# A change to a kernel

A Trainium2 kernel in raw Bass. Each change is traced through the code before it is run; then its result is given, and at the end why.

## The inputs

From the reference program:

~~~python
kernel_name = 'mk_vit_tower_d1_tok_img4096_r4_139fcb'
~~~

The reference program's inputs, by name, type and shape:

~~~text
x: float32 [16, 128, 64, 2]
L0_tok_log_dt: float32 [128]
L0_tok_B: float32 [128, 64, 2]
L0_tok_inv_A_real: float32 [128, 64]
L0_tok_A_imag: float32 [128, 64]
L0_attn_wq: float32 [1024, 1024]
L0_attn_wk: float32 [1024, 1024]
L0_attn_wv: float32 [1024, 1024]
L0_attn_wo: float32 [1024, 1024]
L0_ffn_qweight_t: int8 [1024, 1024]
L0_ffn_wscale: float32 [1024]
L0_ffn_bias: float32 [1024]
~~~

## The kernel

This version passes the check below. Parts that the changes do not touch are left out, as marked.

~~~python
from contextlib import ExitStack
import concourse.bass as bass
from concourse import mybir
F32 = mybir.dt.float32
F16 = mybir.dt.float16
BF16 = mybir.dt.bfloat16
I32 = mybir.dt.int32
I8 = mybir.dt.int8
ALU = mybir.AluOpType
ACT = mybir.ActivationFunctionType
AX_X = mybir.AxisListType.X
P = 128
TWO_PI = 6.283185307179586
LOG2E = 1.4426950408889634
LN2_HI, LN2_LO = 0.693145751953125, 1.42860682030941723e-06
PI2_HI, PI2_MID, PI2_LO = 6.28125, 0.0019350051879882812, 3.0199159819567e-07
ROUND = 12582912.0
SIN_SCALE = 6.2831850
EPS = 1e-5
ROOT_STEPS = 6
MASKED = -1e30
X_SCALE = 256.0
W_TOP = 16384.0
P_SCALE = 16384.0
V_SHIFT = 2.0 ** -11
C_IDENT, C_MASK, C_COS, C_SIN, C_QUARTER, C_QBIAS, C_POWER, C_EPS, C_3HALVES, C_STEP, C_COLS = (
    0, 128, 256, 257, 258, 259, 260, 261, 262, 263, 391)
def fused(eng, chain, out, in0, scalar, in1, op0, op1, between=None):
    between = out if between is None else between
    chain(eng.tensor_scalar(between, in0, scalar, None, op0))
    chain(eng.tensor_tensor(out, between, in1, op1))
# ... lines 32 to 44 left out
def vit_block(nc, x, log_dt, B, inv_A_real, A_imag, wq, wk, wv, wo, w8, wscale, bias, consts, out):
    NB, H, N, _ = x.shape
    L = out.shape[2]
    NA = L // P
    HALF = L // 2
    HEADS, HD = 32, 32
    WAVES = HEADS // 4
    HC = 8
    NCH = H // HC
    assert (NB * NA, H, 2 * N, HEADS * HD) == (P, P, P, L)
    k_dram = nc.dram_tensor("k_dram", (NB * NA, H, P), F32, kind="Internal").ap()
    with ExitStack() as ctx:
        def sb(name, shape, dt=F32, c=ctx):
            return c.enter_context(nc.sbuf_tensor(name, shape, dt))
        def sem(name):
            return ctx.enter_context(nc.semaphore(name))
        cst = sb("cst", [P, C_STEP])
        ident = cst[:, C_IDENT:C_IDENT + P]
# ... lines 63 to 76 left out
        def part_of(space, start, *dims):
            size = 1
            for d in dims:
                size *= d
            t = space[:, start:start + size]
            names = "abcd"[:len(dims)]
            if len(dims) > 1:
                t = t.rearrange(f"p ({' '.join(names)}) -> p {' '.join(names)}", **{c: d for c, d in zip(names[1:], dims[1:])})
            return t, start + size
# ... lines 86 to 91 left out
        def tile_in(m, j):
            return w_in[m % 2][j]
        def tile_arrived(eng, m, j):
            eng.wait_ge(tile_in(m, j), 16 * (m // 2 + 1))
        TURNS = 2 * NA
        def turn_of(g):
            m, t = divmod(g, TURNS)
            return m, t // NA, t % NA
        def weights_turned(pe, bank, tiles, g):
            m, hf, k = turn_of(g)
            if k == 0:
                for j in range(4 * hf, 4 * hf + 4):
                    tile_arrived(pe, m, j)
            for j in range(4):
                last = pe.transpose(bank[:, j], tiles[4 * hf + j][:, k * P:(k + 1) * P], ident)
            last.then_inc(wt_full, 1)
        def weights_high(act, bank, g):
            m, hf, k = turn_of(g)
            act.wait_ge(wt_full, g + 1)
            act.activation(wh[:, m, k, hf * HALF:(hf + 1) * HALF], bank.rearrange("p j c -> p (j c)"),
                           ACT.Copy, scale=wscl[:, m:m + 1]).then_inc(wt_high, 1)
        def weights_low(dve, bank, g):
            m, hf, k = turn_of(g)
            dve.wait_ge(wt_high, g + 1)
            dve.scalar_tensor_tensor(out=wl[:, m, k, hf * HALF:(hf + 1) * HALF],
                                     in0=bank.rearrange("p j c -> p (j c)"), scalar=wscl[:, m:m + 1],
                                     in1=wh[:, m, k, hf * HALF:(hf + 1) * HALF],
                                     op0=ALU.mult, op1=ALU.subtract).then_inc(wt_taken, 1)
        def tile_largest(dve, m, mx, tile, j):
            tile_arrived(dve, m, j)
            return dve.tensor_reduce(mx[:, j:j + 1], tile, AX_X, ALU.max, apply_absolute_value=True)
        def tiles_largest(dve, m, top, mx):
            dve.tensor_reduce(top, mx, AX_X, ALU.max).then_inc(max_rdy, 1)
        def over_partitions(pool, m, allmx, top):
            pool.wait_ge(max_rdy, m + 1)
            pool.partition_all_reduce(allmx, top, P, bass.bass_isa.ReduceOp.max).then_inc(all_rdy, 1)
        def power(dve, chain, m, allmx):
            dve.wait_ge(all_rdy, m + 1)
            chain(dve.tensor_scalar(allmx, allmx, 1e-30, None, ALU.max))
            chain(dve.tensor_scalar(allmx.bitcast(I32), allmx.bitcast(I32), 0x7F800000, None, ALU.bitwise_and))
            chain(dve.reciprocal(wscl[:, m:m + 1], allmx))
            chain(dve.tensor_scalar(unscale[:, m:m + 1], allmx, 1.0 / W_TOP, None, ALU.mult))
            dve.tensor_scalar(wscl[:, m:m + 1], wscl[:, m:m + 1], W_TOP, None, ALU.mult).then_inc(scale_rdy, 1)
            dve.wait_ge(scale_rdy, m + 1)
        with ExitStack() as s12:
            def tb(name, shape, dt=F32, c=s12):
                return c.enter_context(nc.sbuf_tensor(name, shape, dt))
# ... lines 139 to 146 left out
            NT = 2 + 2 * NA + 2 * NB
            groups = [(g, g + 4) for g in range(0, 2 * NB, 4)] + [(2 * NB, 2 * NB + 2)]
            groups += [(g, g + 4) for g in range(2 * NB + 2, NT, 4)]
            X_GROUPS = 2 * NB // 4
            with ExitStack() as s1:
# ... lines 152 to 156 left out
                WB = 4
# ... lines 158 to 169 left out
                def tile(m, j):
                    return tiles1[j // 4][:, j % 4] if m == 1 else nat[:, j]
                xd, _ = part_of(wh[:, 1].rearrange("p k n -> p (k n)").bitcast(F32), 0, 2, NB, N, 2)
                ps_t = s1.enter_context(nc.psum_tensor("ps_t", [P, 4, 4, P], F32))
                ps_w = s1.enter_context(nc.psum_tensor("ps_w", [P, WB, 4, P], F32))
                def source(t):
                    if t < 2 * NB:
                        both_rows = xd[:, t // NB, t % NB]
                    elif t < 2 * NB + 2:
                        both_rows = fr[:, t - 2 * NB]
                    else:
                        t -= 2 * NB + 2
                        both_rows = uw[:, t // NA, t % NA]
                    return both_rows.rearrange("p n r -> p (n r)")
                block = s1.enter_context(nc.Block())
                @block.sync
                def _(sp):
                    sp.dma_start(ex[:, 0, N:N + 1], log_dt.rearrange("(h o) -> h o", o=1)).then_inc(params_in, 16)
                    sp.dma_start(ex[:, 0, 0:N], inv_A_real).then_inc(params_in, 16)
                    sp.dma_start(par[:, 0], A_imag).then_inc(params_in, 16)
                    sp.dma_start(par[:, 1:3].rearrange("p r n -> p (r n)"),
# ... lines 191 to 203 left out
                    def chain(ins):
                        n[0] += 1
                        ins.then_inc(chain_s, 1)
                        pool.wait_ge(chain_s, n[0])
                    def s(i):
                        return w1[:, i, :]
# ... lines 210 to 271 left out
                    def chain(ins):
                        n[0] += 1
                        ins.then_inc(chain_w, 1)
                        dve.wait_ge(chain_w, n[0])
                    def largest(m, part=range(NA)):
                        for j in part:
                            last = tile_largest(dve, m, mx[:, m], tile(m, j), j)
                        if NA - 1 in part:
                            chain(last)
                            tiles_largest(dve, m, tops[:, m:m + 1], mx[:, m])
                    def scale(m):
                        power(dve, chain, m, allmxs[:, m:m + 1])
                    def low(m, part=range(TURNS)):
                        for t in part:
                            g = TURNS * m + t
                            weights_low(dve, ps_w[:, g % WB], g)
# ... lines 288 to 324 left out
                    def into_rows(g):
                        a, b = groups[g]
                        act.wait_ge(tr_full, g + 1)
                        act.activation(rows[:, a:b], ps_t[:, g % 4, 0:b - a], ACT.Copy).then_inc(tr_taken, 1)
                    def matrix_high(m):
                        act.wait_ge(scale_rdy, m + 1)
                        for g in range(TURNS * m, TURNS * (m + 1)):
                            weights_high(act, ps_w[:, g % WB], g)
# ... lines 333 to 350 left out
                    def row_group(g):
                        a, b = groups[g]
                        if g >= 4:
                            pe.wait_ge(tr_taken, g - 3)
                        for t in range(a, b):
                            last = pe.transpose(ps_t[:, g % 4, t - a], source(t), ident)
                        last.then_inc(tr_full, 1)
# ... lines 358 to 371 left out
            with ExitStack() as s2:
# ... lines 373 to 379 left out
                GP = HC // 4
                QUAD = 4
# ... lines 382 to 389 left out
                ANGS, AHEAD = 7, 5
# ... lines 391 to 393 left out
                ps_k = s2.enter_context(nc.psum_tensor("ps_k", [P, 8, 4, P], F32))
                def mag(q):
                    return mags[:, q % QUAD] if q % (2 * QUAD) < QUAD else mags2[:, q % QUAD]
                def ang(q):
                    q %= ANGS
                    return angs[:, q] if q < 4 else angs2[:, q - 4]
                def hs(q):
                    return slice(q * HC, (q + 1) * HC)
                block = s2.enter_context(nc.Block())
                @block.sync
                def _(sp):
                    sp.dma_start(steps, consts[:, C_STEP:C_COLS]).then_inc(step_in, 16)
                    for g in range(H // 4):
                        sp.wait_ge(k_taken, g + 1)
                        sp.dma_start(k_dram[:, 4 * g:4 * g + 4, :], kst[:, g % 2]).then_inc(k_stored[g % 2], 16)
                    for slot_stored in k_stored:
                        sp.wait_ge(slot_stored, 16 * (H // 8))
                @block.gpsimd
                def _(pool):
                    pool.wait_ge(step_in, 16)
                    def turns(q):
                        if q >= ANGS:
                            pool.wait_ge(f2_rdy, q - ANGS + 1)
                        pool.tensor_tensor(ang(q), steps.unsqueeze(1).to_broadcast([P, HC, P]),
                                           frac_row[:, hs(q)].unsqueeze(2).to_broadcast([P, HC, P]),
                                           ALU.mult).then_inc(turn_rdy, 1)
# ... lines 420 to 430 left out
                def _(dve):
                    def angles(q):
                        dve.wait_ge(turn_rdy, q + 1)
                        if q >= 1:
                            dve.wait_ge(ang_rdy, q)
                        a = ang(q)
                        dve.tensor_scalar(rnd, a, quarter, ROUND, ALU.add, ALU.add).then_inc(rnd_rdy, 1)
                        dve.wait_ge(rnd_rdy, q + 1)
                        dve.scalar_tensor_tensor(out=a, in0=rnd, scalar=ROUND, in1=a,
                                                 op0=ALU.subtract, op1=ALU.subtract).then_inc(ang_rdy, 1)
                    def first(q):
                        if q >= 2:
                            dve.wait_ge(k_full, (q - 1) * GP)
                        dve.tensor_tensor(f1a[:, q % 2], xr_rows[:, :, hs(q)].rearrange("p c h -> p h c").unsqueeze(3).to_broadcast([P, HC, NB, NA]),
                                          u_rows[:, :, hs(q)].rearrange("p a h -> p h a").unsqueeze(2).to_broadcast([P, HC, NB, NA]),
                                          ALU.mult).then_inc(f1a_rdy, 1)
                    def second(q):
                        dve.wait_ge(sin_rdy, q + 1)
                        dve.wait_ge(mag_rdy, q + 1)
                        dve.tensor_tensor(mag(q), mag(q), ang(q), ALU.mult).then_inc(f2_rdy, 1)
# ... lines 451 to 458 left out
                def _(act):
                    def magnitudes(q):
                        if q >= 2 * QUAD:
                            act.wait_ge(k_full, (q - 2 * QUAD + 1) * GP)
                        for h in range(HC):
                            last = act.activation(mag(q)[:, h], steps, ACT.Exp, scale=decay_row[:, q * HC + h:q * HC + h + 1])
                        last.then_inc(mag_rdy, 1)
                    def sines(q):
                        act.wait_ge(ang_rdy, q + 1)
                        act.activation(ang(q), ang(q), ACT.Sin, scale=-SIN_SCALE, bias=quarter_bias).then_inc(sin_rdy, 1)
                    def evacuate(q):
                        for g in range(q * GP, (q + 1) * GP):
                            act.wait_ge(k_full, g + 1)
                            if g >= 2:
                                act.wait_ge(k_stored[g % 2], 16 * (g // 2))
                            act.activation(kst[:, g % 2], ps_k[:, g % 8], ACT.Copy).then_inc(k_taken, 1)
                    act.wait_ge(step_in, 16)
                    for q in range(QUAD):
# ... lines 477 to 508 left out
        qr, kr = sb("qr", [P, L]), sb("kr", [P, L])
        qt, kt = sb("qt", [P, 2, NA, P], F16), sb("kt", [P, 2, NA, P], F16)
        vh = sb("vh", [P, HEADS, HD + 1], F16)
        vl = sb("vl", [P, HEADS, HD], F16)
        pr = sb("pr", [P, 2, 4, P])
        pt = sb("pt", [P, 2, 2, 4, P], F16)
        o = sb("o", [P, HEADS, HD])
        ot = sb("ot", [P, 2, NA, P], F16)
        q8 = ot[:, 0].bitcast(BF16)
        q8t = ot[:, 1].bitcast(BF16)
        wsc, bia = sb("wsc", [P, L]), sb("bia", [P, L])
        negmax = sb("negmax", [P, 2, 4])
        rden = sb("rden", [P, 2, 4])
# ... lines 522 to 524 left out
        pj = ctx.enter_context(nc.psum_tensor("pj", [P, 2, HALF], F32))
        sc = ctx.enter_context(nc.psum_tensor("sc", [P, 2, 4, P], F32))
        ptp = ctx.enter_context(nc.psum_tensor("ptp", [P, 2, 4, P], F32))
        ops = ctx.enter_context(nc.psum_tensor("ops", [P, 2, 4, P], F32))
# ... lines 529 to 534 left out
        x_rdy, x_full, x_high, x_low = sem("x_rdy"), sem("x_full"), sem("x_high"), sem("x_low")
        q_full, q_sin, q_rot = sem("q_full"), sem("q_sin"), sem("q_rot")
        k_full3, k_sin, k_rot = sem("k_full3"), sem("k_sin"), sem("k_rot")
        v_full, v_high, v_low = sem("v_full"), sem("v_high"), sem("v_low")
        qt_full, qt_high, qt_low = sem("qt_full"), sem("qt_high"), sem("qt_low")
        kt_full, kt_high, kt_low = sem("kt_full"), sem("kt_high"), sem("kt_low")
        s_full, max_taken, p_rdy = sem("s_full"), sem("max_taken"), sem("p_rdy")
        pt_full, pt_high, pt_low = sem("pt_full"), sem("pt_high"), sem("pt_low")
        pv_full, o_normed = sem("pv_full"), sem("o_normed")
        o_full, o_high, o_low = sem("o_full"), sem("o_high"), sem("o_low")
        op_full, op_taken = sem("op_full"), sem("op_taken")
        x2_rdy, hbias_rdy, q8_rdy = sem("x2_rdy"), sem("hbias_rdy"), sem("q8_rdy")
        q8_full, q8_taken = sem("q8_full"), sem("q8_taken")
        f_full, f_taken, out_rdy = sem("f_full"), sem("f_taken"), sem("out_rdy")
        def need(eng, s, value):
            if not isinstance(value, int) or value > 0:
                eng.wait_ge(s, value)
        def head(w, j):
            return 16 * (w // 4) + 4 * j + w % 4
        def hs_(t, hf):
            return t[:, hf * HALF:(hf + 1) * HALF]
        k_rows = k_dram.rearrange("(c a) h s -> c h a s", a=NA)
        def batch_of(ap, b):
            return ap[b] if isinstance(b, int) else ap[bass.ds(b, 1)].rearrange("o h a s -> (o h) a s")
        def out_of(b):
            return out[b] if isinstance(b, int) else out[bass.ds(b, 1)].rearrange("o h l -> (o h) l")
# ... lines 561 to 564 left out
        O_TURNS = range(3 * TURNS, 4 * TURNS)
        o_mx, o_top, o_all = rden[:].rearrange("p w j -> p (w j)"), negmax[:, 0, 0:1], negmax[:, 1, 0:1]
        def turns_after(n):
            return O_TURNS[5 * (n - 2):5 * (n - 1)] if n >= 2 else ()
        def o_bank(g):
            return (ops, sc)[g // 2 % 2][:, g % 2]
        block = ctx.enter_context(nc.Block())
        @block.sync
        def _(sp):
            def load_kernel(b):
                need(sp, x_full, 2 * b)
                sp.dma_start(kl[:].rearrange("p (a s) -> p a s", s=P), batch_of(k_rows, b)).then_inc(kl_in, 16)
            def load_residual(b):
                need(sp, stored, 16 * b)
                sp.dma_start(hb[:].rearrange("p (a s) -> p a s", s=P), batch_of(k_rows, b)).then_inc(h_in, 16)
            def store(b):
                sp.wait_ge(out_rdy, b + 1)
                sp.dma_start(out_of(b), hb[:]).then_inc(stored, 16)
            load_kernel(0)
            for j in range(NA):
                sp.dma_start(wo_tiles[j], wo[j * P:(j + 1) * P, :]).then_inc(tile_in(3, j), 16)
            load_kernel(1)
            sp.wait_ge(wt_full, 4 * TURNS)
            for n, words in enumerate(w8_words):
                sp.dma_start(words, w8.rearrange("(k p) n -> p k n", p=P)[:, 4 * n:4 * n + 4]).then_inc(w8_in, 16)
            sp.dma_start(wsc[:], wscale.rearrange("(o n) -> o n", o=1).to_broadcast([P, L])).then_inc(rows_in, 16)
            sp.dma_start(bia[:], bias.rearrange("(o n) -> o n", o=1).to_broadcast([P, L])).then_inc(rows_in, 16)
            def iteration(i, prev=True, after=True):
                if after:
                    load_kernel(i + 2)
                if prev:
                    store(i - 1)
                load_residual(i)
            sp.wait_ge(w8_rdy, 1)
            iteration(0, prev=False)
            with sp.Fori(1, NB - 2) as i:
                iteration(i)
            iteration(NB - 2, after=False)
            iteration(NB - 1, after=False)
            store(NB - 1)
            sp.wait_ge(stored, 16 * NB)
        @block.gpsimd
        def _(pool):
            def add_bias(b):
                pool.wait_ge(x2_rdy, b + 1)
                pool.tensor_tensor(hb[:], hb[:], bia[:], ALU.add).then_inc(hbias_rdy, 1)
            def inverse_root(b, which):
                pool.wait_ge(stats_rdy[which], b + 1)
                variance, root, half, poly = (st[:, which, c:c + 1] for c in (13, 16, 17, 18))
                linked = pch_of(b, which)
                todo = ((variance, variance, eps, ALU.add), (root, variance, minus_half, ALU.pow),
                        (half, variance, minus_half, ALU.mult), (poly, root, root, ALU.mult),
                        (poly, poly, half, ALU.mult), (poly, poly, three_halves, ALU.add))
                assert len(todo) == ROOT_STEPS
                for n, step in enumerate(todo):
                    pool.tensor_tensor(*step).then_inc(pch, 1)
                    pool.wait_ge(pch, linked + n + 1)
                pool.tensor_tensor(st[:, which, 19:20], root, poly, ALU.mult).then_inc(root_rdy[which], 1)
            def pch_of(b, which):
                if which:
                    return ROOT_STEPS * (min(b + 3, NB) + b) if isinstance(b, int) else ROOT_STEPS * (2 * b + 3)
                return ROOT_STEPS * b if isinstance(b, int) and b < 2 else ROOT_STEPS * (2 * b - 2)
            inverse_root(0, 0)
            over_partitions(pool, 3, o_all, o_top)
            inverse_root(1, 0)
            pool.wait_ge(w8_in, 32)
            for n, words in enumerate(w8_words):
                pool.tensor_copy(wf[:, 4 * n:4 * n + 4].rearrange("p k n -> p (k n)"),
                                 words.rearrange("p k c -> p (k c)").bitcast(I8)).then_inc(w8_rdy, 1)
            pool.wait_ge(rows_in, 32)
            def iteration(i, prev=True, after=True):
                if prev:
                    inverse_root(i - 1, 1)
                    add_bias(i - 1)
                if after:
                    inverse_root(i + 2, 0)
            iteration(0, prev=False)
            with pool.Fori(1, NB - 2) as i:
                iteration(i)
            iteration(NB - 2, after=False)
# ... lines 645 to 648 left out
        def _(dve):
            def statistics(b, which, src):
                for hf in range(2):
                    last = dve.bn_stats(st[:, which, 6 * hf:6 * hf + 6], hs_(src, hf))
                last.then_inc((sum1, sum2)[which], 1)
                dve.wait_ge((sum1, sum2)[which], b + 1)
                dve.memset(st[:, which, 15:16], 0.0)
                dve.bn_aggr(st[:, which, 12:14], st[:, which, 0:12]).then_inc(stats_rdy[which], 1)
            def normed(b, which, dst, src):
                dve.wait_ge(root_rdy[which], b + 1)
                return dve.tensor_scalar(dst, src, st[:, which, 12:13], st[:, which, 19:20], ALU.subtract, ALU.mult)
            def kernel_statistics(b):
                dve.wait_ge(kl_in, 16 * (b + 1))
                statistics(b, 0, kl)
            def kernel_normed(b):
                normed(b, 0, kl[:], kl[:]).then_inc(x_rdy, 1)
            def residual_statistics(b):
                dve.wait_ge(op_taken, 2 * b + 2)
                statistics(b, 1, hb)
            def residual_normed(b):
                normed(b, 1, tmp[:], hb[:]).then_inc(x2_rdy, 1)
            def linked(ins, count):
                ins.then_inc(dch, 1)
                dve.wait_ge(dch, count)
            def row_largest(b):
                dve.wait_ge(x2_rdy, b + 1)
                linked(dve.tensor_reduce(quant[:, 0:1], tmp[:], AX_X, ALU.max, apply_absolute_value=True), 5 * b + 1)
            def quantise(b):
                linked(dve.tensor_scalar(quant[:, 1:2], quant[:, 0:1], 1.0 / 127.0, None, ALU.mult), 5 * b + 2)
                linked(dve.tensor_scalar(quant[:, 2:3], quant[:, 1:2], 1e-12, None, ALU.max), 5 * b + 3)
                linked(dve.reciprocal(quant[:, 2:3], quant[:, 2:3]), 5 * b + 4)
                dve.tensor_scalar(tmp[:], tmp[:], quant[:, 2:3], ROUND, ALU.mult, ALU.add).then_inc(dch, 1)
            def rounded(b):
                dve.wait_ge(dch, 5 * b + 5)
                dve.tensor_scalar(q8.rearrange("p k t -> p (k t)"), tmp[:], ROUND, None, ALU.subtract).then_inc(q8_rdy, 1)
            def low_part(b, hf, bank, high_done, psum_scale, high, low, done):
                dve.wait_ge(high_done, 2 * b + hf + 1)
                ks = slice(4 * hf, 4 * hf + 4)
                dve.scalar_tensor_tensor(out=low[:, ks], in0=bank[:, hf], scalar=psum_scale,
                                         in1=high[:, ks], op0=ALU.mult, op1=ALU.subtract).then_inc(done, 1)
            def values_low(b, hf):
                dve.wait_ge(v_high, 2 * b + hf + 1)
                hh = slice(16 * hf, 16 * hf + 16)
                dve.scalar_tensor_tensor(out=vl[:, hh], in0=pj[:, hf].rearrange("p (j d) -> p j d", d=HD), scalar=V_SHIFT / X_SCALE,
                                         in1=vh[:, hh, 0:HD], op0=ALU.mult, op1=ALU.subtract).then_inc(v_low, 1)
            def probabilities_low(i, w):
                dve.wait_ge(pt_high, WAVES * i + w + 1)
                dve.scalar_tensor_tensor(out=pt[:, w % 2, 1], in0=ptp[:, w % 2], scalar=P_SCALE, in1=pt[:, w % 2, 0],
                                         op0=ALU.mult, op1=ALU.subtract).then_inc(pt_low, 1)
            def rotate(b, hf, sin_done, c, dst, done):
                dve.wait_ge(sin_done, 2 * b + hf + 1)
                s3, t3, d3 = (a.rearrange("p (m r) -> p m r", r=2) for a in (pj[:, hf], sinp[:], hs_(dst, hf)))
                dve.scalar_tensor_tensor(out=d3[:, :, 0], in0=s3[:, :, 0], scalar=c, in1=t3[:, :, 1],
                                         op0=ALU.mult, op1=ALU.subtract)
                dve.scalar_tensor_tensor(out=d3[:, :, 1], in0=s3[:, :, 1], scalar=c, in1=t3[:, :, 0],
                                         op0=ALU.mult, op1=ALU.add).then_inc(done, 1)
            def add_mask(i, w):
                dve.wait_ge(s_full, WAVES * i + w + 1)
                s4 = sc[:, w % 2]
                dve.tensor_tensor(s4, s4, mask.unsqueeze(1).to_broadcast([P, 4, P]), ALU.add).then_inc(masked, 1)
            def maxima(i, w):
                dve.wait_ge(masked, WAVES * i + w + 1)
                dve.tensor_reduce(negmax[:, w % 2], sc[:, w % 2], AX_X, ALU.max, negate=True).then_inc(max_taken, 1)
            def normalise(i, w):
                dve.wait_ge(pv_full, WAVES * i + w + 1)
                res = ops[:, w % 2].rearrange("p k t -> p (k t)")[:, 0:4 * (HD + 1)].rearrange("p (j d) -> p j d", d=HD + 1)
                dve.reciprocal(rden[:, w % 2], res[:, :, HD]).then_inc(den_rdy, 1)
                dve.wait_ge(den_rdy, WAVES * i + w + 1)
                dve.tensor_tensor(o[:, head(w, 0):head(w, 3) + 1:4], res[:, :, 0:HD],
                                  rden[:, w % 2].unsqueeze(2).to_broadcast([P, 4, HD]), ALU.mult).then_inc(o_normed, 1)
            def ffn_out(b, hf):
                dve.wait_ge(f_full, 2 * b + hf + 1)
                dve.scalar_tensor_tensor(out=hs_(tmp, hf), in0=pj[:, hf], scalar=quant[:, 1:2], in1=hs_(wsc, hf),
                                         op0=ALU.mult, op1=ALU.mult).then_inc(f_taken, 1)
                dve.wait_ge(f_taken, 2 * b + hf + 1)
                if hf == 0:
                    dve.wait_ge(hbias_rdy, b + 1)
                last = dve.tensor_tensor(hs_(hb, hf), hs_(hb, hf), hs_(tmp, hf), ALU.add)
                if hf == 1:
                    last.then_inc(out_rdy, 1)
            def residual(b, hf):
                if hf == 0:
                    dve.wait_ge(h_in, 16 * (b + 1))
                dve.wait_ge(op_full, 2 * b + hf + 1)
                dve.scalar_tensor_tensor(out=hs_(hb, hf), in0=pj[:, hf], scalar=coef[:, 4:5], in1=hs_(hb, hf),
                                         op0=ALU.mult, op1=ALU.add).then_inc(op_taken, 1)
            for m, sc_ in ((0, HD ** -0.5 / X_SCALE), (1, 1.0 / X_SCALE)):
                for r, t in enumerate((cosine, sine)):
# ... lines 737 to 751 left out
            def chain(ins):
                steps_done[0] += 1
                ins.then_inc(chain_o, 1)
                dve.wait_ge(chain_o, steps_done[0])
# ... lines 756 to 779 left out
                    low_part(b, hf, *parts)
            dve.wait_ge(rows_in, 32)
            def iteration(i, prev=True, nxt=True, after=True):
                for step in range(WAVES + 2):
                    if step < WAVES:
                        add_mask(i, step)
                    if nxt and 1 <= step <= WAVES:
                        probabilities_low(i, step - 1)
                    if step < WAVES:
                        maxima(i, step)
                    if not nxt and 1 <= step <= WAVES:
                        probabilities_low(i, step - 1)
                    if step >= 2:
                        normalise(i, step - 2)
                    if prev:
                        if step == 0:
                            residual_statistics(i - 1)
                        if step == 1:
                            residual_normed(i - 1)
                        if step == 2:
                            row_largest(i - 1)
                        if step == 5:
                            quantise(i - 1)
                        if step == 7:
                            rounded(i - 1)
                    if nxt and step == 8:
                        values_low(i + 1, 0)
                    if after and step == 8:
                        kernel_statistics(i + 2)
                    if nxt:
                        if step in (1, 3):
                            rotate(i + 1, step // 2, *queries)
                        if step in (4, 6):
                            rotate(i + 1, step // 2 - 2, *keys)
                if nxt:
                    values_low(i + 1, 1)
                if after:
                    kernel_normed(i + 2)
                if prev:
                    ffn_out(i - 1, 0)
                for hf in range(2):
                    low_part(i, hf, *o_parts)
                if prev:
                    ffn_out(i - 1, 1)
                if after:
                    for hf in range(2):
                        low_part(i + 2, hf, *x_parts)
                if nxt:
                    for hf in range(2):
                        low_part(i + 1, hf, *qt_parts)
                residual(i, 0)
                if nxt:
                    for hf in range(2):
                        low_part(i + 1, hf, *kt_parts)
                residual(i, 1)
# ... lines 835 to 848 left out
        def _(act):
            def high_part(b, hf, bank, full, scale, high, done):
                act.wait_ge(full, 2 * b + hf + 1)
                act.activation(high[:, 4 * hf:4 * hf + 4], bank[:, hf], ACT.Copy,
                               scale=scale).then_inc(done, 1)
            def sine_part(b, hf, full, c, done, last_used, n):
                act.wait_ge(full, 2 * b + hf + 1)
                need(act, last_used, n)
                act.activation(sinp[:], pj[:, hf], ACT.Copy, scale=c).then_inc(done, 1)
            def queries_sine(b, hf):
                last = (k_rot, 2 * b) if hf == 0 else (q_rot, 2 * b + 1)
                sine_part(b, hf, q_full, coef[:, 1:2], q_sin, *last)
            def keys_sine(b, hf):
                last = (q_rot, 2 * b + 2) if hf == 0 else (k_rot, 2 * b + 1)
                sine_part(b, hf, k_full3, coef[:, 3:4], k_sin, *last)
            def values_high(b, hf):
                act.wait_ge(v_full, 2 * b + hf + 1)
                need(act, pv_full, WAVES * b - (WAVES // 2 if hf == 0 else 0))
                act.activation(vh[:, 16 * hf:16 * hf + 16, 0:HD], pj[:, hf].rearrange("p (j d) -> p j d", d=HD), ACT.Copy,
                               scale=V_SHIFT / X_SCALE).then_inc(v_high, 1)
            def probabilities(i, w):
                act.wait_ge(max_taken, WAVES * i + w + 1)
                need(act, pt_full, WAVES * i + w - 1)
                for j in range(4):
                    last = act.activation(pr[:, w % 2, j], sc[:, w % 2, j], ACT.Exp, bias=negmax[:, w % 2, j:j + 1])
                last.then_inc(p_rdy, 1)
            def probabilities_high(i, w):
                act.wait_ge(pt_full, WAVES * i + w + 1)
                need(act, pv_full, WAVES * i + w - 1)
                act.activation(pt[:, w % 2, 0], ptp[:, w % 2], ACT.Copy, scale=P_SCALE).then_inc(pt_high, 1)
            def quantised_back(b, hf):
                act.wait_ge(q8_full, 2 * b + hf + 1)
                act.activation(q8t[:, 4 * hf:4 * hf + 4], sc[:, hf].rearrange("p j c -> p (j c)").bitcast(BF16)[:, 0:HALF].rearrange("p (k t) -> p k t", t=P),
                               ACT.Copy).then_inc(q8_taken, 1)
            x_parts = (ptp, x_full, X_SCALE, xth, x_high)
            qt_parts = (sc, qt_full, 1.0, qt[:, 0], qt_high)
# ... lines 885 to 894 left out
                    weights_high(act, o_bank(g), g)
            for b, parts in ((0, qt_parts), (0, kt_parts), (1, x_parts)):
                for hf in range(2):
                    high_part(b, hf, *parts)
            def iteration(i, prev=True, nxt=True, after=True):
                for step in range(WAVES + 1):
                    if step >= 1:
                        probabilities_high(i, step - 1)
                    if step < WAVES:
                        probabilities(i, step)
                    elif nxt:
                        values_high(i + 1, 0)
                    if nxt and step in (1, 3):
                        queries_sine(i + 1, step // 2)
                    if nxt and step in (4, 6):
                        keys_sine(i + 1, step // 2 - 2)
                if prev:
                    quantised_back(i - 1, 0)
                    quantised_back(i - 1, 1)
                if nxt:
                    values_high(i + 1, 1)
                for hf in range(2):
                    high_part(i, hf, *o_parts)
                if after:
                    for hf in range(2):
                        high_part(i + 2, hf, *x_parts)
                if nxt:
                    for parts in (qt_parts, kt_parts):
                        for hf in range(2):
                            high_part(i + 1, hf, *parts)
# ... lines 925 to 932 left out
        def _(pe):
            def transposes(src, hf, bank, full):
                for k in range(4):
                    last = pe.transpose(bank[:, hf, k], src[:, 4 * hf + k], ident)
                last.then_inc(full, 1)
            def products(m, hf, high, low, full, parts=range(3)):
                hx = slice(hf * HALF, (hf + 1) * HALF)
                todo = [(k, a, w) for k in range(NA) for a, w in ((high, wh), (high, wl), (low, wh))]
                for n, (k, a, w) in enumerate(todo):
                    if n // NA in parts:
                        last = pe.matmul(pj[:, hf], a[:, k], w[:, m, k, hx], start=n == 0, stop=n == len(todo) - 1)
                if 2 in parts:
                    last.then_inc(full, 1)
            def scores(i, w):
                if w < 2:
                    pe.wait_ge(kt_low, 2 * i + w + 1)
                need(pe, p_rdy, WAVES * i + w - 1)
                g = slice(HD * (w % 4), HD * (w % 4) + HD)
                for c in range(4):
                    chunk = 4 * (w // 4) + c
                    for n, (qp, kp) in enumerate(((0, 0), (0, 1), (1, 0))):
                        last = pe.matmul(sc[:, w % 2, c], qt[g, qp, chunk], kt[g, kp, chunk], start=n == 0, stop=n == 2)
                last.then_inc(s_full, 1)
            def turn(i, w):
                pe.wait_ge(p_rdy, WAVES * i + w + 1)
                need(pe, pt_low, WAVES * i + w - 1)
                for j in range(4):
                    last = pe.transpose(ptp[:, w % 2, j], pr[:, w % 2, j], ident)
                last.then_inc(pt_full, 1)
            def weigh(i, w):
                pe.wait_ge(pt_low, WAVES * i + w + 1)
                need(pe, o_normed, WAVES * i + w - 1)
                for j in range(4):
                    at, h = j * (HD + 1), head(w, j)
                    pe.matmul(oview[:, w % 2, at:at + HD + 1], pt[:, w % 2, 0, j], vh[:, h], start=True, stop=False)
                    pe.matmul(oview[:, w % 2, at:at + HD], pt[:, w % 2, 0, j], vl[:, h], start=False, stop=False)
                    last = pe.matmul(oview[:, w % 2, at:at + HD + 1], pt[:, w % 2, 1, j], vh[:, h], start=False, stop=True)
                last.then_inc(pv_full, 1)
            def ffn(b, hf):
                pe.wait_ge(q8_taken, 2 * b + 2)
                for k in range(NA):
                    last = pe.matmul(pj[:, hf], q8t[:, k], wf[:, k, hf * HALF:(hf + 1) * HALF], start=k == 0, stop=k == NA - 1)
                last.then_inc(f_full, 1)
            def quantised(b):
                pe.wait_ge(q8_rdy, b + 1)
                for hf in range(2):
                    dst = sc[:, hf].rearrange("p j c -> p (j c)").bitcast(BF16)
                    for k in range(4):
                        last = pe.transpose(dst[:, k * P:(k + 1) * P], q8[:, 4 * hf + k], identb[:])
                    last.then_inc(q8_full, 1)
            kl3, q3, k3 = (t[:].rearrange("p (k t) -> p k t", t=P) for t in (kl, qr, kr))
            o3 = o[:].rearrange("p (k j) d -> p k (j d)", j=4)
# ... lines 985 to 1006 left out
            def iteration(i, prev=True, nxt=True, after=True):
                def projections(step):
                    if step == 0:
                        pe.wait_ge(x_low, 2 * (i + 1) + 2)
                        if prev:
                            pe.wait_ge(op_taken, 2 * (i - 1) + 1)
                        else:
                            pe.wait_ge(v_low, 1)
                        products(0, 0, xth, xtl, q_full, (0, 1))
                    if step == 1:
                        products(0, 0, xth, xtl, q_full, (2,))
                        if prev:
                            pe.wait_ge(op_taken, 2 * (i - 1) + 2)
                        else:
                            pe.wait_ge(v_low, 2)
                        products(0, 1, xth, xtl, q_full, (0,))
                    if step == 2:
                        products(0, 1, xth, xtl, q_full, (1, 2))
                    if step == 3:
                        pe.wait_ge(q_rot, 2 * (i + 1) + 1)
                        products(1, 0, xth, xtl, k_full3, (0, 1))
                    if step == 4:
                        products(1, 0, xth, xtl, k_full3, (2,))
                        pe.wait_ge(q_rot, 2 * (i + 1) + 2)
                        products(1, 1, xth, xtl, k_full3, (0,))
                    if step == 5:
                        products(1, 1, xth, xtl, k_full3, (1, 2))
                    if step == 6:
                        pe.wait_ge(k_rot, 2 * (i + 1) + 1)
                        products(2, 0, xth, xtl, v_full, (0, 1))
                    if step == 7:
                        products(2, 0, xth, xtl, v_full, (2,))
                        pe.wait_ge(k_rot, 2 * (i + 1) + 2)
                        products(2, 1, xth, xtl, v_full, (0,))
                for step in range(WAVES):
                    scores(i, step)
                    if step >= 1:
                        turn(i, step - 1)
                    if step >= 2:
                        weigh(i, step - 2)
                    if nxt:
                        projections(step)
                turn(i, WAVES - 1)
                weigh(i, WAVES - 2)
                if nxt:
                    products(2, 1, xth, xtl, v_full, (1,))
                if prev:
                    quantised(i - 1)
                if nxt:
                    products(2, 1, xth, xtl, v_full, (2,))
                weigh(i, WAVES - 1)
                if prev:
                    for hf in range(2):
                        if nxt:
# ... lines 1061 to 1063 left out
                        ffn(i - 1, hf)
                pe.wait_ge(o_normed, WAVES * i + WAVES)
                for hf in range(2):
                    transposes(o3, hf, ops, o_full)
# ... lines 1068 to 1086 left out
            iteration(0, prev=False)
            pe.wait_ge(w8_rdy, 2)
            with pe.Fori(1, NB - 2) as i:
                iteration(i)
            iteration(NB - 2, after=False)
            iteration(NB - 1, nxt=False, after=False)
            quantised(NB - 1)
            for hf in range(2):
                pe.wait_ge(op_taken, 2 * (NB - 1) + hf + 1)
                ffn(NB - 1, hf)
_INS = ["x", "L0_tok_log_dt", "L0_tok_B", "L0_tok_inv_A_real", "L0_tok_A_imag", "L0_attn_wq", "L0_attn_wk",
        "L0_attn_wv", "L0_attn_wo", "L0_ffn_qweight_t", "L0_ffn_wscale", "L0_ffn_bias"]
def kernel(**inputs):
    import numpy as _np
    import concourse.bacc as _bacc
    from concourse import mybir as _mybir
    from concourse.bass_utils import run_bass_kernel_spmd as _run
    nc = _bacc.Bacc("TRN2", target_bir_lowering=False, num_devices=1)
    arrays, args = {}, []
    for name in _INS:
        a = _np.ascontiguousarray(inputs[name])
        if a.dtype == _np.int8:
            a = a.view(_np.int32)
        arrays[f"in_{name}"] = a
        args.append(nc.dram_tensor(f"in_{name}", a.shape, _mybir.dt.from_np(a.dtype), kind="ExternalInput").ap())
# ... lines 1112 to 1123 left out
    args.append(nc.dram_tensor("in_consts", cst.shape, _mybir.dt.float32, kind="ExternalInput").ap())
    args.append(nc.dram_tensor("out", (16, 128, 1024), _mybir.dt.float32, kind="ExternalOutput").ap())
# ... lines 1126 to 1129 left out
~~~

## The check

Each version is built for the chip and then run in the instruction-level simulator with its race detector on. The run must end, and the outputs must be finite and agree with the reference within bounds. A version can fail by a data race, a semaphore race, a deadlock, NaN or inf, wrong values, a read of memory that it has not written, or a refusal by the build. The simulator fills memory that was never written with NaN and refuses most reads of bytes that still belong to an earlier tile. The race detector takes semaphore waits and drains, with what follows from them, as order. Queue order serves between TensorE's matmuls and transposes, except in the row-tile case below; on another engine it does not order a compute instruction's write after an earlier compute instruction's read, whatever the distance. It also counts as data races, when nothing orders them, two engines on one PSUM bank and 32-partition quadrant, reads included; two matmuls from different row tiles of one tiling mode into one bank and quadrant; and two Pool instructions in which different Q7 cores both read or both write the same 16 partitions, the cores being counted from each operand's start partition. A wait on an engine's compute instruction covers its earlier compute instructions. Most reads of SBUF or PSUM bytes last written under another tensor's name are refused, padding included.

## Change 1, to the kernel above

~~~diff
--- before.py
+++ after.py
@@ -21,7 +21,7 @@
 MASKED = -1e30
 X_SCALE = 256.0
 W_TOP = 16384.0
-P_SCALE = 16384.0
+P_BIAS = 9.70406052783923
 V_SHIFT = 2.0 ** -11
 C_IDENT, C_MASK, C_COS, C_SIN, C_QUARTER, C_QBIAS, C_POWER, C_EPS, C_3HALVES, C_STEP, C_COLS = (
     0, 128, 256, 257, 258, 259, 260, 261, 262, 263, 391)
@@ -512,6 +512,7 @@
         vl = sb("vl", [P, HEADS, HD], F16)
         pr = sb("pr", [P, 2, 4, P])
         pt = sb("pt", [P, 2, 2, 4, P], F16)
+        psp = sb("psp", [P, 2, 2, 4 * P], F16)
         o = sb("o", [P, HEADS, HD])
         ot = sb("ot", [P, 2, NA, P], F16)
         q8 = ot[:, 0].bitcast(BF16)
@@ -538,8 +539,10 @@
         v_full, v_high, v_low = sem("v_full"), sem("v_high"), sem("v_low")
         qt_full, qt_high, qt_low = sem("qt_full"), sem("qt_high"), sem("qt_low")
         kt_full, kt_high, kt_low = sem("kt_full"), sem("kt_high"), sem("kt_low")
-        s_full, max_taken, p_rdy = sem("s_full"), sem("max_taken"), sem("p_rdy")
-        pt_full, pt_high, pt_low = sem("pt_full"), sem("pt_high"), sem("pt_low")
+        s_full, max_found, max_taken, p_rdy = sem("s_full"), sem("max_found"), sem("max_taken"), sem("p_rdy")
+        ph_rdy, pl_rdy = sem("ph_rdy"), sem("pl_rdy")
+        ph_turned = [sem("ph_turned0"), sem("ph_turned1")]
+        pl_turned = [sem("pl_turned0"), sem("pl_turned1")]
         pv_full, o_normed = sem("pv_full"), sem("o_normed")
         o_full, o_high, o_low = sem("o_full"), sem("o_high"), sem("o_low")
         op_full, op_taken = sem("op_full"), sem("op_taken")
@@ -589,15 +592,23 @@
                 sp.dma_start(words, w8.rearrange("(k p) n -> p k n", p=P)[:, 4 * n:4 * n + 4]).then_inc(w8_in, 16)
             sp.dma_start(wsc[:], wscale.rearrange("(o n) -> o n", o=1).to_broadcast([P, L])).then_inc(rows_in, 16)
             sp.dma_start(bia[:], bias.rearrange("(o n) -> o n", o=1).to_broadcast([P, L])).then_inc(rows_in, 16)
+            def probabilities_turned(i, w):
+                sp.wait_ge(ph_rdy, WAVES * i + w + 1)
+                need(sp, pv_full, WAVES * i + w - 1)
+                sp.dma_start_transpose(pt[:, w % 2, 0], psp[:, w % 2, 0]).then_inc(ph_turned[w % 2], 16)
+                sp.wait_ge(pl_rdy, WAVES * i + w + 1)
+                sp.dma_start_transpose(pt[:, w % 2, 1], psp[:, w % 2, 1]).then_inc(pl_turned[w % 2], 16)
             def iteration(i, prev=True, after=True):
                 if after:
                     load_kernel(i + 2)
+                for w in range(WAVES):
+                    probabilities_turned(i, w)
                 if prev:
                     store(i - 1)
                 load_residual(i)
             sp.wait_ge(w8_rdy, 1)
             iteration(0, prev=False)
-            with sp.Fori(1, NB - 2) as i:
+            for i in range(1, NB - 2):
                 iteration(i)
             iteration(NB - 2, after=False)
             iteration(NB - 1, after=False)
@@ -632,10 +643,18 @@
                 pool.tensor_copy(wf[:, 4 * n:4 * n + 4].rearrange("p k n -> p (k n)"),
                                  words.rearrange("p k c -> p (k c)").bitcast(I8)).then_inc(w8_rdy, 1)
             pool.wait_ge(rows_in, 32)
+            def probabilities_low(i, w):
+                pool.wait_ge(ph_rdy, WAVES * i + w + 1)
+                need(pool, pl_turned[w % 2], 16 * (WAVES // 2 * i + w // 2))
+                pool.tensor_tensor(psp[:, w % 2, 1], pr[:, w % 2].rearrange("p j t -> p (j t)"), psp[:, w % 2, 0],
+                                   ALU.subtract).then_inc(pl_rdy, 1)
             def iteration(i, prev=True, after=True):
-                if prev:
-                    inverse_root(i - 1, 1)
-                    add_bias(i - 1)
+                for w in range(WAVES):
+                    probabilities_low(i, w)
+                    if prev and w == 0:
+                        inverse_root(i - 1, 1)
+                    if prev and w == 1:
+                        add_bias(i - 1)
                 if after:
                     inverse_root(i + 2, 0)
             iteration(0, prev=False)
@@ -691,10 +710,6 @@
                 hh = slice(16 * hf, 16 * hf + 16)
                 dve.scalar_tensor_tensor(out=vl[:, hh], in0=pj[:, hf].rearrange("p (j d) -> p j d", d=HD), scalar=V_SHIFT / X_SCALE,
                                          in1=vh[:, hh, 0:HD], op0=ALU.mult, op1=ALU.subtract).then_inc(v_low, 1)
-            def probabilities_low(i, w):
-                dve.wait_ge(pt_high, WAVES * i + w + 1)
-                dve.scalar_tensor_tensor(out=pt[:, w % 2, 1], in0=ptp[:, w % 2], scalar=P_SCALE, in1=pt[:, w % 2, 0],
-                                         op0=ALU.mult, op1=ALU.subtract).then_inc(pt_low, 1)
             def rotate(b, hf, sin_done, c, dst, done):
                 dve.wait_ge(sin_done, 2 * b + hf + 1)
                 s3, t3, d3 = (a.rearrange("p (m r) -> p m r", r=2) for a in (pj[:, hf], sinp[:], hs_(dst, hf)))
@@ -708,7 +723,9 @@
                 dve.tensor_tensor(s4, s4, mask.unsqueeze(1).to_broadcast([P, 4, P]), ALU.add).then_inc(masked, 1)
             def maxima(i, w):
                 dve.wait_ge(masked, WAVES * i + w + 1)
-                dve.tensor_reduce(negmax[:, w % 2], sc[:, w % 2], AX_X, ALU.max, negate=True).then_inc(max_taken, 1)
+                dve.tensor_reduce(negmax[:, w % 2], sc[:, w % 2], AX_X, ALU.max, negate=True).then_inc(max_found, 1)
+                dve.wait_ge(max_found, WAVES * i + w + 1)
+                dve.tensor_scalar(negmax[:, w % 2], negmax[:, w % 2], P_BIAS, None, ALU.add).then_inc(max_taken, 1)
             def normalise(i, w):
                 dve.wait_ge(pv_full, WAVES * i + w + 1)
                 res = ops[:, w % 2].rearrange("p k t -> p (k t)")[:, 0:4 * (HD + 1)].rearrange("p (j d) -> p j d", d=HD + 1)
@@ -783,12 +800,8 @@
                 for step in range(WAVES + 2):
                     if step < WAVES:
                         add_mask(i, step)
-                    if nxt and 1 <= step <= WAVES:
-                        probabilities_low(i, step - 1)
                     if step < WAVES:
                         maxima(i, step)
-                    if not nxt and 1 <= step <= WAVES:
-                        probabilities_low(i, step - 1)
                     if step >= 2:
                         normalise(i, step - 2)
                     if prev:
@@ -868,14 +881,14 @@
                                scale=V_SHIFT / X_SCALE).then_inc(v_high, 1)
             def probabilities(i, w):
                 act.wait_ge(max_taken, WAVES * i + w + 1)
-                need(act, pt_full, WAVES * i + w - 1)
+                need(act, pl_rdy, WAVES * i + w - 1)
                 for j in range(4):
                     last = act.activation(pr[:, w % 2, j], sc[:, w % 2, j], ACT.Exp, bias=negmax[:, w % 2, j:j + 1])
                 last.then_inc(p_rdy, 1)
             def probabilities_high(i, w):
-                act.wait_ge(pt_full, WAVES * i + w + 1)
-                need(act, pv_full, WAVES * i + w - 1)
-                act.activation(pt[:, w % 2, 0], ptp[:, w % 2], ACT.Copy, scale=P_SCALE).then_inc(pt_high, 1)
+                act.wait_ge(p_rdy, WAVES * i + w + 1)
+                need(act, ph_turned[w % 2], 16 * (WAVES // 2 * i + w // 2))
+                act.activation(psp[:, w % 2, 0], pr[:, w % 2].rearrange("p j t -> p (j t)"), ACT.Copy).then_inc(ph_rdy, 1)
             def quantised_back(b, hf):
                 act.wait_ge(q8_full, 2 * b + hf + 1)
                 act.activation(q8t[:, 4 * hf:4 * hf + 4], sc[:, hf].rearrange("p j c -> p (j c)").bitcast(BF16)[:, 0:HALF].rearrange("p (k t) -> p k t", t=P),
@@ -898,10 +911,9 @@
                     high_part(b, hf, *parts)
             def iteration(i, prev=True, nxt=True, after=True):
                 for step in range(WAVES + 1):
-                    if step >= 1:
-                        probabilities_high(i, step - 1)
                     if step < WAVES:
                         probabilities(i, step)
+                        probabilities_high(i, step)
                     elif nxt:
                         values_high(i + 1, 0)
                     if nxt and step in (1, 3):
@@ -953,14 +965,9 @@
                     for n, (qp, kp) in enumerate(((0, 0), (0, 1), (1, 0))):
                         last = pe.matmul(sc[:, w % 2, c], qt[g, qp, chunk], kt[g, kp, chunk], start=n == 0, stop=n == 2)
                 last.then_inc(s_full, 1)
-            def turn(i, w):
-                pe.wait_ge(p_rdy, WAVES * i + w + 1)
-                need(pe, pt_low, WAVES * i + w - 1)
-                for j in range(4):
-                    last = pe.transpose(ptp[:, w % 2, j], pr[:, w % 2, j], ident)
-                last.then_inc(pt_full, 1)
             def weigh(i, w):
-                pe.wait_ge(pt_low, WAVES * i + w + 1)
+                pe.wait_ge(ph_turned[w % 2], 16 * (WAVES // 2 * i + w // 2 + 1))
+                pe.wait_ge(pl_turned[w % 2], 16 * (WAVES // 2 * i + w // 2 + 1))
                 need(pe, o_normed, WAVES * i + w - 1)
                 for j in range(4):
                     at, h = j * (HD + 1), head(w, j)
@@ -973,8 +980,9 @@
                 for k in range(NA):
                     last = pe.matmul(pj[:, hf], q8t[:, k], wf[:, k, hf * HALF:(hf + 1) * HALF], start=k == 0, stop=k == NA - 1)
                 last.then_inc(f_full, 1)
-            def quantised(b):
+            def quantised(b, i):
                 pe.wait_ge(q8_rdy, b + 1)
+                pe.wait_ge(p_rdy, WAVES * i + WAVES)
                 for hf in range(2):
                     dst = sc[:, hf].rearrange("p j c -> p (j c)").bitcast(BF16)
                     for k in range(4):
@@ -1040,18 +1048,15 @@
                         products(2, 1, xth, xtl, v_full, (0,))
                 for step in range(WAVES):
                     scores(i, step)
-                    if step >= 1:
-                        turn(i, step - 1)
                     if step >= 2:
                         weigh(i, step - 2)
                     if nxt:
                         projections(step)
-                turn(i, WAVES - 1)
                 weigh(i, WAVES - 2)
                 if nxt:
                     products(2, 1, xth, xtl, v_full, (1,))
                 if prev:
-                    quantised(i - 1)
+                    quantised(i - 1, i)
                 if nxt:
                     products(2, 1, xth, xtl, v_full, (2,))
                 weigh(i, WAVES - 1)
@@ -1090,7 +1095,7 @@
                 iteration(i)
             iteration(NB - 2, after=False)
             iteration(NB - 1, nxt=False, after=False)
-            quantised(NB - 1)
+            quantised(NB - 1, NB - 1)
             for hf in range(2):
                 pe.wait_ge(op_taken, 2 * (NB - 1) + hf + 1)
                 ffn(NB - 1, hf)
@@ -1101,7 +1106,7 @@
     import concourse.bacc as _bacc
     from concourse import mybir as _mybir
     from concourse.bass_utils import run_bass_kernel_spmd as _run
-    nc = _bacc.Bacc("TRN2", target_bir_lowering=False, num_devices=1)
+    nc = _bacc.Bacc("TRN2", target_bir_lowering=False, num_devices=1, dynamic_dma_scratch_size=2048)
     arrays, args = {}, []
     for name in _INS:
         a = _np.ascontiguousarray(inputs[name])
~~~

### Trace

1. The diff, in order.
 - `P_SCALE` becomes `P_BIAS` = 9.70406.
 - `psp` [P,2,2,512] F16 is added.
 - `pt_full/pt_high/pt_low` go. `max_found`, `ph_rdy`, `pl_rdy`, `ph_turned[2]` and `pl_turned[2]` come.
 - SP gains `probabilities_turned`, and its loop is unrolled.
 - Pool gains `probabilities_low`, and its iteration is reordered.
 - DVE loses `probabilities_low`, and `maxima` adds the bias.
 - ACT `probabilities` and `probabilities_high` get new waits and the target `psp`.
 - PE loses `turn` (bank `ptp`), `weigh` waits on the DMA semaphores, and `quantised` takes `i`.
 - `dynamic_dma_scratch_size=2048` is passed.

2. Constant. exp(s - max + ln 16384) peaks at 16384, as ln 16384 = 14 x 0.693147 = 9.70406. The old code multiplied the transposed exp by 16384 before the F16 split. The new code has the factor in `pr`, so high and low parts carry the same scale. F16 holds 16384. Masked entries give 0, and values stay finite.

3. Is the bias add on `negmax` ordered? `tensor_reduce(... negate=True).then_inc(max_found, 1)` is followed by `wait_ge(max_found, WAVES * i + w + 1)`, one increment per wave, so the in-place add reads landed data. Overwriting the slot of wave w-2: `add_mask` waits `s_full` of w, PE `scores` waited `p_rdy` of 8i+w-1, and that is after ACT read `negmax` for w-2. The chain is complete.

4. Does ACT overwrite `pr` too early? Wave w needs `pl_rdy` >= 8i+w-1, so Pool has finished wave w-2. Pool waited `ph_rdy` of w-2, so ACT's own read in `probabilities_high` is also done. For i=0, w=0,1 the value is not positive and no earlier wave has used the slot. At i=1, w=0 it is 7: waves 0..6 done, and slot 0 was last used by wave 6. Good.

5. `psp` high half: ACT waits `ph_turned[w % 2]` >= 16*(4i + w//2). At i=0, w=2 that is 16: the transpose of wave 0 has landed. At i=1, w=1 it is 64: four odd waves. At i=15, w=7 it is 16*63. Low half: Pool waits the same values of `pl_turned`. Pool reads `pr` and `psp[..,0]` after `ph_rdy`, and ACT's `p_rdy` wait precedes its copy. Writers cover all 512 columns of both halves before any DMA reads them.

6. `pt`: SP waits `pv_full` >= 8i+w-1, so `weigh` of w-2 is complete before either half is rewritten; the second half's DMA follows that same wait. PE waits 16*(4i + w//2 + 1) on both semaphores. Can two DMAs share one semaphore in flight? The next `ph_turned[w % 2]` DMA is behind `ph_rdy` of w+2, which is behind ACT's wait for the previous full count; Pool's wait does the same for `pl_turned`. So no partial counts mix, which is the hazard the Trainium skill's DMA page describes for shared semaphores.

7. Is the transpose legal? Source [128, 512] F16 in SBUF, destination [128, 4, 128] F16 in SBUF, from SP. The skill's DMA page asks for HWDGE, a 2-byte dtype, partitions in multiples of 16, an SBUF destination and 32-byte alignment; the offsets are multiples of 1024 bytes within their tensors. By blocks, pt[t, j, q] = psp[q, 128j+t], which is what four PE transposes gave. All transposes come from SP, so there is one transposing stream. The builder's shape check is not printed.

8. Pool operands: SBUF only, F32 and F16 inputs, F16 output. Start partitions agree, so each core stays on its own partitions. The `inverse_root` order (i-1,1) then (i+2,0) is kept, so `pch_of` still counts right.

9. `ptp` after `turn` goes: it remains the `x_parts` bank. PE refills it for x(i+2) in iteration i, after step 0 waited `x_low` of 2(i+1)+2. The earlier readers are done.

10. `sc` after `turn` goes: does `quantised` overwrite wave 7's scores? `wait_ge(p_rdy, WAVES * i + WAVES)` closes it. In iteration 0 there is no `quantised`, but `weigh(0,7)` waits `ph_turned`, which follows `ph_rdy`, which follows `p_rdy` 8, ahead of the end-of-iteration transposes. For `ops`, `weigh` follows `max_taken` through ACT and SP, which covers the DVE work on that bank issued before that increment, and its own `o_normed` wait covers `normalise` of w-2.

11. Other DVE rewrites once ordered by `pt_high`: `rden` and `o` follow `pv_full`, behind PE's `o_normed` wait. `values_low` follows `v_high`, behind ACT's `pv_full` wait (8i+4 for the first half). `tmp` follows `out_rdy` through SP's store, `stored`, `h_in` and `residual`. `st` follows `x2_rdy` or the x chain. No gap appears.

12. Deadlock, a middle trip. SP `load_kernel(i+2)` needs `x_full` 2i+4, produced at the end of iteration i-1. Then eight pairs of transposes need ACT, Pool and `pv_full`. Pool's low(0) needs only DVE step 0 and ACT step 0; then `inverse_root(i-1,1)` needs step-0 statistics, and DVE step 1 gets `root_rdy`. low(1) needs `maxima(1)`, issued before `residual_normed`; `add_bias` needs `x2_rdy` of that step. DVE step 2 `normalise(0)` needs `weigh(0)` in PE step 2, whose inputs need ACT step 0, Pool low(0) and SP.

13. The end of that trip: `quantised` needs `q8_rdy` from DVE step 7, whose `normalise(5)` needs `weigh(5)` in PE step 7, earlier. `p_rdy` 8i+8 needs only `maxima(7)`. `weigh(7)` follows and feeds `normalise(7)`. `store(i-1)` comes after all transposes; `out_rdy` then arrives in the DVE tail, and `residual(i,0)` waits on `h_in` only after `ffn_out(i-1,1)`. No cycle. Trip 0 lacks the i-1 parts; the last lacks next-batch work and closes likewise.

14. The unrolled SP loop passes integers; `batch_of` and `out_of` take them. The other engines' loops form the same counts from `i`. In step 6's terms the last pair reaches 16*64 per semaphore.

15. Space: `psp` adds 4 KiB per partition, while the scratch argument is cut to 2 KiB from the skill's 16 KiB carveout. The total cannot be formed. The printed Pool code issues no DMA. Lines left out inside `iteration` and `kernel` cannot be checked.

16. Weighing: every printed chain closes. The riskiest new access is the DMA transpose rewriting `pt`, closed by `need(sp, pv_full, WAVES * i + w - 1)` and the two `pe.wait_ge` lines in `weigh`. The residual doubt is a builder refusal of the transpose's shapes. The forecast is a pass.

Verdict before the run: it passes the check (chance of passing: 77 in 100).

### Result

The version passed the check. It also gave the right result on a Trainium2 chip.

## Why change 1 passed

A near version failed with a data race:

~~~text
PsumBankConflict: PSUM bank conflict (core 0): PE WRITE(sc) and the earlier Activation READ(sc) both use PSUM bank 3, partitions 0-31, and nothing orders them: the earlier instruction is Activation instruction #372 and engine PE is only synchronized with Activation instructions through #368.
Prior Instruction I-3522 : ACT Activation out=[dt.float32@pr_set+896:[[1024, 128], [1, 128]]] in=[dt.float32@sc_set+896:[[1024, 128], [1, 128]], dt.float32@negmax_set+7:[[8, 128], [1, 1]], 1, 0] func=ActivationFunctionType.Exp  update:S[p_rdy]++1
[cut]
~~~

From that version to this one:

~~~diff
--- before.py
+++ after.py
@@ -609,5 +609,5 @@
             sp.wait_ge(w8_rdy, 1)
             iteration(0, prev=False)
-            with sp.Fori(1, NB - 2) as i:
+            for i in range(1, NB - 2):
                 iteration(i)
             iteration(NB - 2, after=False)
@@ -981,6 +981,7 @@
                     last = pe.matmul(pj[:, hf], q8t[:, k], wf[:, k, hf * HALF:(hf + 1) * HALF], start=k == 0, stop=k == NA - 1)
                 last.then_inc(f_full, 1)
-            def quantised(b):
+            def quantised(b, i):
                 pe.wait_ge(q8_rdy, b + 1)
+                pe.wait_ge(p_rdy, WAVES * i + WAVES)
                 for hf in range(2):
                     dst = sc[:, hf].rearrange("p j c -> p (j c)").bitcast(BF16)
@@ -1056,5 +1057,5 @@
                     products(2, 1, xth, xtl, v_full, (1,))
                 if prev:
-                    quantised(i - 1)
+                    quantised(i - 1, i)
                 if nxt:
                     products(2, 1, xth, xtl, v_full, (2,))
@@ -1095,5 +1096,5 @@
             iteration(NB - 2, after=False)
             iteration(NB - 1, nxt=False, after=False)
-            quantised(NB - 1)
+            quantised(NB - 1, NB - 1)
             for hf in range(2):
                 pe.wait_ge(op_taken, 2 * (NB - 1) + hf + 1)
~~~

Removing `turn` also removed its `pe.wait_ge(p_rdy, WAVES * i + w + 1)`. For wave 7 that wait stood before `quantised(i - 1)`, which transposes into `sc[:, 0]` and `sc[:, 1]`. Wave 7's scores sit in `sc[:, 1]`, where ACT's four `ACT.Exp` instructions read them. PE's next wave-7 wait, in `weigh(i, WAVES - 1)`, comes only after `quantised`.

The new `pe.wait_ge(p_rdy, WAVES * i + WAVES)` restores the order; at i = 1 it waits for 16, the count after that trip's wave 7.

The near version lacked this line. Its message names a PE write of `sc` against an ACT Exp reading `sc_set+896` with `negmax_set+7`: 896 = 7 × 128, so slot 1, j = 3, the last Exp of an odd wave. PE was ordered only through #368, and #368 to #372 spans one wave's four Exps. The writer is likely `quantised` with hf = 1 over wave 7; the printed message gives no writer instruction. `sc[:, 0]` was already covered, since `weigh(i, WAVES - 2)` waits on wave 6's transposes. The deciding rule, that two engines on one bank and quadrant need an order, is in the message; the Trainium skill's PSUM page states it too.

The trace in hindsight. The forecast was right. Step 10 decided it, naming the overwrite of wave 7's scores and its closing line, though step 16 ranked the DMA rewrite of `pt` as riskier.

Step 12, "needs only DVE step 0 and ACT step 0", is false: Pool's low(0) also waits `pl_turned[0]` for 64·i, 64 at i = 1. Step 13, "needs only `maxima(7)`", is false: ACT also waits `pl_rdy` for 8i+6, 14 at i = 1. Both extra waits are met by earlier work, so no cycle follows.

Step 9's refill of `ptp` rests on left-out PE lines. Step 15's scratch reading is a guess. The pass settles that the build accepted the transpose's shapes and the space.

To carry over. When a block that feeds one consumer is removed, list every later write on that engine which relied on its wait; here a PE wait on `p_rdy` also guarded the reuse of the score bank by `quantised`.
